# A change to a kernel

A Trainium2 kernel in Tile. Each change is traced through the code before it is run; then its result is given, and at the end why.

## The inputs

The reference program's inputs, by name, type and shape:

~~~text
x: float32 [1, 256, 1024]
ctx_4096: float32 [1, 4096, 1024]
L0_xattn_Wq: float32 [1536, 1024]
L0_xattn_Wk: float32 [384, 1024]
L0_xattn_Wv: float32 [384, 1024]
L0_xattn_Wo: float32 [1024, 1536]
L0_attn_w_q: float32 [1024, 1024]
L0_attn_w_k: float32 [1024, 1024]
L0_attn_w_v: float32 [1024, 1024]
L0_attn_w_out: float32 [1024, 1024]
L0_ffn_route_w: float32 [8, 1024]
L0_ffn_A: float32 [8, 16, 1024]
L0_ffn_Bw: float32 [8, 1024, 16]
L1_xattn_Wq: float32 [1024, 1024]
L1_xattn_Wk: float32 [1024, 256]
L1_xattn_Wv: float32 [1024, 256]
L1_xattn_Wo: float32 [1024, 1024]
L1_attn_Wq: float32 [1024, 1024]
L1_attn_Wk: float32 [1024, 256]
L1_attn_Wv: float32 [1024, 256]
L1_attn_Wo: float32 [1024, 1024]
L1_attn_cos: float32 [1024, 32]
L1_attn_sin: float32 [1024, 32]
L1_ffn_rmsnorm_weight: float32 [1024]
L1_ffn_Wg: float32 [2752, 1024]
L1_ffn_Wu: float32 [2752, 1024]
L1_ffn_Wd: float32 [1024, 2752]
~~~

## The kernel

This version passes the check below. Parts that the changes do not touch are left out, as marked.

~~~python
from contextlib import ExitStack
import concourse.bass as bass
import concourse.tile as tile
from concourse import mybir
from concourse.masks import make_identity
from concourse._compat import with_exitstack
F32 = mybir.dt.float32
F32R = mybir.dt.float32r
BF = mybir.dt.bfloat16
I32 = mybir.dt.int32
U32 = mybir.dt.uint32
AF = mybir.ActivationFunctionType
ALU = mybir.AluOpType
AX = mybir.AxisListType
PSUM = bass.MemoryType.PSUM
DRAM = bass.MemoryType.DRAM
D = 1024
NC8 = 8
Q = 256
# ... lines 20 to 22 left out
def f32(ap):
    return ap.bitcast(F32)
def plain(ap):
    return ap.bitcast(F32) if ap.dtype == F32R else ap
class K:
# ... lines 28 to 30 left out
    def load(self, dst, src):
        self.nc.sync.dma_start(out=plain(dst), in_=plain(src))
    def split(self, hi, lo, src, hi_eng="act", lo_eng="dve"):
# ... lines 34 to 40 left out
    def mm3(self, out, lh, ll, rh, rl, start, stop):
        mm = self.nc.tensor.matmul
        mm(out, lhsT=lh, rhs=rh, start=start, stop=False)
        mm(out, lhsT=lh, rhs=rl, start=False, stop=False)
        mm(out, lhsT=ll, rhs=rh, start=False, stop=stop)
def setup(k):
    nc, tc, ctx = k.nc, k.tc, k.ctx
    const = ctx.enter_context(tc.tile_pool(name="const", bufs=1))
    k.const = const
    k.ident = const.tile([128, 128], F32, name="ident")
# ... lines 51 to 54 left out
    k.st = {}
    k.dram = ctx.enter_context(tc.tile_pool(name="scratch", bufs=1, space=DRAM))
# ... lines 57 to 69 left out
def x_final(k, t, n):
    if n == 0:
        k.st[t] = k.const.tile([128, 2, 6], F32, tag=f"ln_st{t}", name=f"ln_st{t}", bufs=2)
# ... lines 73 to 83 left out
def transpose_split(k, ps, t, src, hi, lo, tag="ps"):
# ... lines 85 to 93 left out
def ln_transposed(k, sp, ps, xn, hi, lo, tag="ps"):
    for t in range(2):
        layernorm(k, sp, t, xn[:, t, :])
        transpose_split(k, ps, t, xn[:, t, :], hi, lo, tag)
# ... lines 98 to 100 left out
def l0_xattn(k):
# ... lines 102 to 111 left out
    with ExitStack() as ph:
        qp = ph.enter_context(tc.tile_pool(name="q0", bufs=1))
        qh = qp.tile([97, 16, Q], F32R, name="q0h")
        ql = qp.tile([96, 16, Q], F32R, name="q0l")
        with ExitStack() as pa:
            wst = pa.enter_context(tc.tile_pool(name="a_wst", bufs=3))
            cp = pa.enter_context(tc.tile_pool(name="a_ctx", bufs=2))
            wkp = pa.enter_context(tc.tile_pool(name="a_wk", bufs=1))
            wp = pa.enter_context(tc.tile_pool(name="a_w", bufs=1))
            op = pa.enter_context(tc.tile_pool(name="a_out", bufs=2))
            sm = pa.enter_context(tc.tile_pool(name="a_small", bufs=1))
# ... lines 123 to 129 left out
                p = ps.tile([128, 512], F32, tag="ps", name="q_ps")
# ... lines 131 to 166 left out
                    p = ps.tile([128, 512], F32, tag="ps", name="k_ps")
# ... lines 168 to 177 left out
            def max_row(j):
                mx = sm.tile([128, 8], F32, tag="mx", name="mx0", bufs=2)
# ... lines 180 to 183 left out
                        p = ps.tile([128, 512], F32, tag="ps", name="mt_ps")
# ... lines 185 to 189 left out
                p = ps.tile([128, 512], F32, tag="ps", name="mt_ps")
# ... lines 191 to 221 left out
                    p = ps.tile([128, 512], F32, tag="ps", name="v_ps")
# ... lines 223 to 231 left out
            kvw = kv_weights()
# ... lines 233 to 247 left out
            xn = cp.tile([128, 2, D], F32, tag="craw", name="xn")
# ... lines 249 to 264 left out
        with ExitStack() as pb:
            op = pb.enter_context(tc.tile_pool(name="b_o", bufs=1))
            wop = pb.enter_context(tc.tile_pool(name="b_wo", bufs=1))
            pp = pb.enter_context(tc.tile_pool(name="b_p", bufs=4))
# ... lines 269 to 273 left out
            sc = float(1.0 / 96.0 ** 0.5)
            parts = [(0, 9), (9, 9), (18, 8), (26, 8)]
            part_of = {t0 + i: n for n, (t0, c) in enumerate(parts) for i in range(c)}
            def kv_load(j, n):
# ... lines 278 to 283 left out
                for dst, src in ((kh[:, :c * 128], k0h[j, :, t0 * 128:(t0 + c) * 128]), (kl[:, :c * 128], k0l[j, :, t0 * 128:(t0 + c) * 128]),
                                 (vh[:, :c, :], v0h[j, :, t0:t0 + c, :]), (vl[:, :c, :], v0l[j, :, t0:t0 + c, :])):
                    q.dma_start(out=plain(dst), in_=plain(src))
                return kh, kl, vh, vl
            def scores(j, st, kv):
                kh, kl, vh, vl = kv
                c0 = (st - parts[part_of[st]][0]) * 128
# ... lines 291 to 297 left out
                eh = pp.tile([128, 2, 512], F32R, tag="eh", name="eh")
                e = pp.tile([128, 2, 512], F32, tag="e", name="e", bufs=2)
                el = pp.tile([128, 2, 512], F32R, tag="el", name="el")
                nc.scalar.activation(eh, p, AF.Exp, scale=sc)
                nc.scalar.activation(e, p, AF.Exp, scale=sc)
                nc.vector.tensor_tensor(el, e, f32(eh), ALU.subtract)
                return eh, el
            def av(o, st, kv, e):
                kh, kl, vh, vl = kv
                eh, el = e
                i = st - parts[part_of[st]][0]
                for u in range(2):
                    nc.tensor.matmul(o[:97, u, :], lhsT=vh[:, i, :], rhs=eh[:, u, :], start=st == 0, stop=False)
                    nc.tensor.matmul(o[:96, u, :], lhsT=vl[:, i, :], rhs=eh[:, u, :], start=False, stop=False)
                    nc.tensor.matmul(o[:97, u, :], lhsT=vh[:, i, :], rhs=el[:, u, :], start=False, stop=st == NT - 1)
            def wo_load(j, n):
                raw = wop.tile([128, 3, 512], F32, tag="wor", name="wor", bufs=1)
                k.load(raw, ap["wo0"][j][:, :, n * 512:(n + 1) * 512])
                wh = wop.tile([128, 3, 512], F32R, tag="woh", name="woh", bufs=2)
                wl = wop.tile([128, 3, 512], F32R, tag="wol", name="wol", bufs=2)
                k.split(wh, wl, raw, lo_eng="pool")
                return wh, wl
            def finish(j, o, ws):
                os_ = op.tile([97, 4, Q], F32, tag="os", name="os")
                nc.scalar.copy(os_.rearrange("p h q -> p (h q)"), o[:97].rearrange("p u q -> p (u q)"))
                yield
                d = psx.tile([128, 512], F32, tag="x", name="den")
                for c in range(8):
                    nc.tensor.transpose(d[:, c:c + 1], os_[96:97, c // 2, (c % 2) * 128:(c % 2 + 1) * 128], k.ident[96:97, 96:97])
# ... lines 327 to 329 left out
                at = op.tile([128, 3, Q], F32, tag="at", name="at")
                for u in range(2):
                    b = psx.tile([128, 512], F32, tag="x", name="bc")
                    for c in range(4):
                        nc.tensor.matmul(b[:96, c * 128:(c + 1) * 128], lhsT=rc[:, 4 * u + c:4 * u + c + 1].to_broadcast([128, 96]),
                                         rhs=k.ident, start=True, stop=True)
                    for v in range(2):
                        h = 2 * u + v
                        for r0 in (0, 32, 64):
                            c, r1 = divmod(96 * h + r0, 128)
                            nc.vector.tensor_tensor(at[r1:r1 + 32, c, :], os_[r0:r0 + 32, h, :], b[r0:r0 + 32, v * Q:(v + 1) * Q], ALU.mult)
                        yield
                ah = op.tile([128, 3, Q], F32R, tag="ah", name="ah")
                al = op.tile([128, 3, Q], F32R, tag="al", name="al")
                k.split(ah, al, at)
                yield
                for n in range(2):
                    wh, wl = ws[n]
                    for t in range(2):
                        p = psx.tile([128, 512], F32, tag="x", name="xo")
                        for c in range(3):
                            k.mm3(p, ah[:, c, t * 128:(t + 1) * 128], al[:, c, t * 128:(t + 1) * 128],
                                  wh[:, c, :], wl[:, c, :], c == 0, c == 2)
                        xs = k.x[:, t, n * 512:(n + 1) * 512]
                        nc.vector.tensor_tensor(xs, xs, p, ALU.add)
# ... lines 355 to 360 left out
            steps = [(j, st) for j in range(4) for st in range(NT)]
# ... lines 362 to 365 left out
            for n in range(len(steps) + 2):
                if n < len(steps):
                    j, st = steps[n]
                    if (j, st) == (3, 0):
# ... lines 370 to 373 left out
                    kn = (j, part_of[st])
                    if kn not in kvs:
                        kvs[kn] = kv_load(*kn)
                    pend.append((j, st, kvs[kn], scores(j, st, kvs[kn])))
                if n >= 2:
# ... lines 379 to 383 left out
                    if pst in (18, 22):
                        wo.append(wo_load(pj, len(wo)))
# ... lines 386 to 393 left out
class SecondPass:
    def __init__(self, k, es):
        self.k, self.es = k, es
    def begin(self):
# ... lines 398 to 404 left out
        k.load(raw[:, :, :128], k.ap["wkb"][0])
        k.split(self.wkh, self.wkl, raw[:, :, :128], lo_eng="pool")
        raw = self.raw()
        k.load(raw, k.ap["wv1"][0])
        k.split(self.wvh, self.wvl, raw, lo_eng="pool")
# ... lines 410 to 416 left out
    def pieces(self, fp, fps):
        k, nc = self.k, self.k.nc
        for b in range(NB):
            s0 = b * BLK
            raw = self.raw()
            k.load(raw, k.ap["ctx"][b])
            ch, cl = [], []
            for u in range(4):
                h = fp.tile([128, 2, BLK], F32R, tag="f_ch", name="f_ch", bufs=6)
                l = fp.tile([128, 2, BLK], F32R, tag="f_cl", name="f_cl", bufs=6)
                k.split(h, l, raw[:, 2 * u:2 * u + 2, :], lo_eng="pool")
                ch.append(h)
                cl.append(l)
# ... lines 430 to 436 left out
            nc.scalar.copy(kf, p[:, :BLK])
            nc.scalar.copy(kh, kf)
            nc.gpsimd.tensor_tensor(kl, kf, f32(kh), ALU.subtract)
            k.load(k.k1h[128:256, s0:s0 + BLK], kh)
            k.load(k.k1l[128:256, s0:s0 + BLK], kl)
            v = fp.tile([128, 2, 8, 32], F32, tag="f_v", name="f_v", bufs=2)
            for t in range(2):
                p = fps.tile([128, 512], F32, tag="fps", name="f_vps")
                for c in range(8):
                    yield
                    k.mm3(p[:, :256], ch[c // 2][:, c % 2, t * 128:(t + 1) * 128], cl[c // 2][:, c % 2, t * 128:(t + 1) * 128],
                          self.wvh[:, c, :], self.wvl[:, c, :], c == 0, c == 7)
                nc.scalar.copy(v[:, t], p[:, :256].rearrange("p (g d) -> p g d", g=8))
            for t in range(2):
                k.load(k.v1[:, :, 2 * b + t, :].rearrange("g p d -> p g d"), v[:, t])
def proj(k, ps, xh, xl, t, wh, wl, n):
    p = ps.tile([128, 512], F32, tag="ps", name="proj")
    for c in range(8):
        k.mm3(p[:, :n], xh[:, c, t * 128:(t + 1) * 128], xl[:, c, t * 128:(t + 1) * 128], wh[:, c, :], wl[:, c, :], c == 0, c == 7)
    return p[:, :n]
def weights(k, wp, src, n=256, lo_eng="both"):
    raw = wp.tile([128, 8, n], F32, tag="w_raw", name="w_raw", bufs=2)
    k.load(raw, src)
    wh = wp.tile([128, 8, n], F32R, tag="w_hi", name="w_hi", bufs=2)
    wl = wp.tile([128, 8, n], F32R, tag="w_lo", name="w_lo", bufs=2)
    for u in range(2):
# ... lines 463 to 473 stand in the diff
        if c % 2:
            x_final(k, t, c // 2)
def masks(k):
    nc = k.nc
    k.identb = k.const.tile([128, 128], BF, name="identb")
    nc.vector.tensor_copy(k.identb, k.ident)
    z = k.const.tile([128, 128], F32, name="mask_f")
    nc.gpsimd.memset(z, 0.0)
# ... lines 482 to 516 stand in the diff
    for n in range(3):
        p = ps.tile([128, 4, 128], F32, tag="ps", name="pt")
        for i in range(4):
            nc.tensor.transpose(p[:, i], pr[:, i, n * 128:(n + 1) * 128], k.ident)
        if n == 1:
# ... lines 522 to 528 stand in the diff
        mm(o[r0:r0 + d, c0 + 128:c0 + 256], lhsT=v[:, 0, :], rhs=pt[:, 1, i], start=True, stop=False)
        mm(o[r0:r0 + d, c0 + 128:c0 + 256], lhsT=v[:, 1, :], rhs=pt[:, 2, i], start=False, stop=True)
class Later:
    def __init__(self, lag):
        self.lag, self.held = lag, []
    def add(self, f):
        self.held.append(f)
        if len(self.held) > self.lag:
            self.run()
    def run(self):
        f = self.held.pop(0)
        if f is not None:
            f()
    def flush(self):
        while self.held:
            self.run()
def rope(k, sp, p, d, cs, pairs):
    nc = k.nc
    n = 256 // d
    pv = p.rearrange("p (h d) -> p h d", d=d)
    a = sp.tile([128, n, d], F32, tag="r_a", name="r_a", bufs=2)
    b = sp.tile([128, n, d], F32, tag="r_b", name="r_b", bufs=2)
    r = sp.tile([128, 256], F32, tag="r_o", name="r_o", bufs=2 if d == 64 else 4)
    nc.vector.tensor_tensor(a, pv, cs[:, 0, :].unsqueeze(1).to_broadcast([128, n, d]), ALU.mult)
    for to, fr in pairs:
        nc.vector.tensor_tensor(b[:, :, to], pv[:, :, fr], cs[:, 1, to].unsqueeze(1).to_broadcast([128, n, d // 2]), ALU.mult)
    nc.gpsimd.tensor_tensor(r, a.rearrange("p h d -> p (h d)"), b.rearrange("p h d -> p (h d)"), ALU.add)
    return r
def l0_attn(k, wp, sp, ps):
    nc, ap = k.nc, k.ap
    xn = sp.tile([128, 2, D], F32, tag="xn", name="xn1")
    xh = sp.tile([128, 8, Q], F32R, tag="xh", name="xh1")
    xl = sp.tile([128, 8, Q], F32R, tag="xl", name="xl1")
    ln_transposed(k, sp, ps, xn, xh, xl)
    cs = sp.tile([128, 2, 2, 64], F32, name="cs0")
    k.load(cs, ap["rope0"])
    qT = sp.tile([128, 8, Q], F32, tag="qT", name="qT")
    kT = sp.tile([128, 8, Q], F32, tag="kT", name="kT")
    v = sp.tile([128, 2, D], F32, tag="xn", name="v0")
    ah = sp.tile([128, 8, Q], F32R, tag="xh", name="ah1")
    al = sp.tile([128, 8, Q], F32R, tag="xl", name="al1")
    pairs = ((slice(0, 64, 2), slice(1, 64, 2)), (slice(1, 64, 2), slice(0, 64, 2)))
    later = Later(1)
    def rows(dst, g, t, r):
        def turn():
            p = ps.tile([128, 2, 128], F32, tag="ps", name="qt")
            for u in range(2):
                nc.tensor.transpose(p[:, u], r[:, u * 128:(u + 1) * 128], k.ident)
            nc.scalar.copy(dst[:, 2 * g:2 * g + 2, t * 128:(t + 1) * 128], p)
        return turn
    for g in range(4):
        for nm, dst in (("wq2", qT), ("wk2", kT)):
            wh, wl = weights(k, wp, ap[nm][g])
            for t in range(2):
                later.add(rows(dst, g, t, rope(k, sp, proj(k, ps, xh, xl, t, wh, wl, 256), 64, cs[:, t], pairs)))
        wh, wl = weights(k, wp, ap["wv2"][g])
        for t in range(2):
# ... lines 586 to 606 stand in the diff
    values(*last)
    out_proj(k, ps, wp, ap["wo2"], ah, al)
def l0_ffn(k, wp, sp, ps):
    nc, ap = k.nc, k.ap
    mm = nc.tensor.matmul
    ra = sp.tile([128, 8, 136], F32, tag="c_pt", name="ra", bufs=2)
    k.load(ra, ap["ra"])
    bw = sp.tile([128, D], F32, tag="kT", name="bw")
    k.load(bw, ap["bw"])
    it = sp.tile([128, 8], F32, name="it")
    nc.gpsimd.iota(it, pattern=[[1, 8]], base=0, channel_multiplier=0, allow_small_or_imprecise_dtypes=True)
    xn = sp.tile([128, 2, D], F32, tag="xn", name="xn2")
    xt = sp.tile([128, 8, Q], F32, tag="qT", name="xt2")
    ln_transposed(k, sp, ps, xn, xt, None)
    whT = sp.tile([128, 2, 128], F32, name="whT")
    for t in range(2):
        p = ps.tile([128, 512], F32, tag="ps", name="ra_ps")
        for c in range(8):
            mm(p[:, :136], lhsT=xt[:, c, t * 128:(t + 1) * 128], rhs=ra[:, c, :], start=c == 0, stop=c == 7)
        lg = sp.tile([128, 136], F32, tag="lg", name="lg", bufs=2)
        nc.scalar.copy(lg, p[:, :136])
# ... lines 628 to 634 left out
        nc.vector.tensor_scalar(rw, it, fi, m8[:, 0:1], ALU.is_equal, ALU.mult)
        wh = sp.tile([128, 8, 16], F32, tag="wh", name="wh", bufs=2)
        nc.vector.tensor_tensor(wh, lg[:, 8:136].rearrange("p (e r) -> p e r", r=16),
                                rw.unsqueeze(2).to_broadcast([128, 8, 16]), ALU.mult)
        p = ps.tile([128, 512], F32, tag="ps", name="wh_ps")
        nc.tensor.transpose(p[:, :128], wh.rearrange("p e r -> p (e r)"), k.ident)
        nc.scalar.copy(whT[:, t, :], p[:, :128])
        for n in range(2):
            p = ps.tile([128, 512], F32, tag="ps", name="bw_ps")
            mm(p, lhsT=whT[:, t, :], rhs=bw[:, n * 512:(n + 1) * 512], start=True, stop=True)
            xs = k.x[:, t, n * 512:(n + 1) * 512]
            nc.vector.tensor_tensor(xs, xs, p, ALU.add)
            x_final(k, t, n)
class L1Cross:
    NS = CTX // 128
    def __init__(self, k, es):
        self.k = k
        tc = k.tc
        self.qp = es.enter_context(tc.tile_pool(name="d_q", bufs=1))
        self.psm = es.enter_context(tc.tile_pool(name="d_psm", bufs=2, space=PSUM))
        self.psx = es.enter_context(tc.tile_pool(name="d_psx", bufs=1, space=PSUM))
        self.qs = self.qp.tile([97, 8, 4, Q], F32R, name="qs")
        self.kst = []
        self.ks = {}
        for i in range(2):
            self.new_kst(self.qp)
    def new_kst(self, pool):
        t = pool.tile([97, CTX], F32R, name=f"kst{len(self.kst)}")
        self.k.nc.gpsimd.memset(f32(t[96:97, :]), 1.0)
        self.kst.append(t)
    def keys(self, g):
        k = self.k
        kk = self.kst[g % 3]
        for r0, src in ((0, k.k1h), (32, k.k1l), (64, k.k1h)):
            k.load(kk[r0:r0 + 32, :], src[32 * g:32 * g + 32, :])
        self.ks[g] = kk
    def queries(self):
        k, nc, qs = self.k, self.k.nc, self.qs
        with ExitStack() as e2:
            sp = e2.enter_context(k.tc.tile_pool(name="d_x", bufs=1))
            ps = e2.enter_context(k.tc.tile_pool(name="d_xps", bufs=2, space=PSUM))
            xn = sp.tile([128, 2, D], F32, name="xn3")
            xh = sp.tile([128, 8, Q], F32R, name="xh3")
            xl = sp.tile([128, 8, Q], F32R, name="xl3")
            ln_transposed(k, sp, ps, xn, xh, xl)
            for g in range(8):
                wh, wl = weights(k, sp, k.ap["wq3"][g], 128)
                p = ps.tile([128, 512], F32, tag="ps", name="q_ps")
                for c in range(8):
                    k.mm3(p[:, :Q], wh[:, c, :], wl[:, c, :], xh[:, c, :], xl[:, c, :], c == 0, c == 7)
                for j in range(4):
                    pj = p[32 * j:32 * j + 32, :Q]
                    nc.scalar.copy(qs[0:32, g, j, :], pj)
                    nc.vector.tensor_tensor(qs[64:96, g, j, :], pj, f32(qs[0:32, g, j, :]), ALU.subtract)
                nc.vector.tensor_copy(qs[32:64, g, :, :], f32(qs[0:32, g, :, :]))
    def maxima(self, g):
        k, nc, qs = self.k, self.k.nc, self.qs
        part = self.qp.tile([128, 8, 8], F32, tag="part", name="part", bufs=2)
        for jt in range(8):
            j, t = divmod(jt, 2)
            for sb in range(8):
                p = self.psm.tile([128, 512], F32, tag="ps", name="mx_ps")
                nc.tensor.matmul(p, lhsT=qs[0:96, g, j, t * 128:(t + 1) * 128], rhs=self.ks[g][0:96, sb * 512:(sb + 1) * 512],
                                 start=True, stop=True)
                nc.vector.tensor_reduce(part[:, jt, sb:sb + 1], p, AX.X, ALU.max)
                if jt < 7 or sb < 7:
                    yield
        mx = self.qp.tile([128, 8], F32, tag="mx", name="mx1", bufs=2)
        nc.vector.tensor_reduce(mx, part, AX.X, ALU.max)
        p = self.psx.tile([128, 512], F32, tag="x", name="mt")
        nc.tensor.transpose(p[:8, :128], mx, k.ident)
        mrow = self.qp.tile([8, 128], F32R, tag="mrow", name="mrow1", bufs=2)
        nc.vector.tensor_scalar(mrow, p[:8, :128], -1.0, None, ALU.mult)
        ms = k.dram.tile([8, 128], F32R, name=f"m_l1_{g}")
        k.load(ms, mrow)
        k.load(qs[96:97, g].rearrange("o j q -> o (j q)"), ms.rearrange("(o c) q -> o (c q)", o=1))
        yield
    def attention(self):
        k, nc, qs = self.k, self.k.nc, self.qs
        mm = nc.tensor.matmul
        sc = float(32.0 ** -0.5)
        NS = self.NS
        with ExitStack() as es:
            tc = k.tc
            pp = es.enter_context(tc.tile_pool(name="d_p", bufs=1, side="right"))
            wp = es.enter_context(tc.tile_pool(name="d_w", bufs=2, side="right"))
            pss = es.enter_context(tc.tile_pool(name="d_pss", bufs=2, space=PSUM, side="right"))
            pso = es.enter_context(tc.tile_pool(name="d_pso", bufs=1, space=PSUM, side="right"))
            self.new_kst(pp)
            vst = [pp.tile([128, NS, 33], F32, name=f"vst{i}") for i in range(2)]
            for v in vst:
                nc.gpsimd.memset(v[:, :, 32:33], 1.0)
            def values(g):
                vv = vst[g % 2]
                k.load(vv[:, :, 0:32], k.v1[g])
                return vv
            def wo_load(g):
                raw = wp.tile([128, D], F32, tag="wor", name="wor")
                k.load(raw, k.ap["wo3"][g])
                wh = wp.tile([128, D], F32R, tag="woh", name="woh")
                wl = wp.tile([128, D], F32R, tag="wol", name="wol")
                k.split(wh, wl, raw, lo_eng="pool")
                return wh, wl
            def finish(g, o, wh, wl):
                os_ = pp.tile([128, 512], F32, tag="os", name="os1")
                for u in range(2):
                    nc.scalar.copy(os_[64 * u:64 * u + 33], o[64 * u:64 * u + 33])
                yield
                rc = pp.tile([128, 8], F32, tag="rc", name="rc3")
                for u, pool, tag in ((0, self.psx, "x"), (1, self.psm, "ps")):
                    d = pool.tile([128, 512], F32, tag=tag, name="den3")
                    r = 64 * u + 32
                    for c in range(4):
                        nc.tensor.transpose(d[:, c:c + 1], os_[r:r + 1, c * 128:(c + 1) * 128], k.ident[r:r + 1, r:r + 1])
# ... lines 749 to 751 left out
                for t in range(2):
                    for j in range(4):
                        mm(b[32 * j:32 * j + 32, t * 128:(t + 1) * 128], lhsT=rc[:, 2 * j + t:2 * j + t + 1].to_broadcast([128, 32]),
                           rhs=k.ident, start=True, stop=True)
                at = pp.tile([128, Q], F32, tag="at", name="at")
                for j in range(4):
                    u, v = divmod(j, 2)
                    nc.vector.tensor_tensor(at[32 * j:32 * j + 32, :], os_[64 * u:64 * u + 32, v * Q:(v + 1) * Q],
                                            b[32 * j:32 * j + 32, :Q], ALU.mult)
                yield
                ah = pp.tile([128, Q], F32R, tag="ah", name="ah3")
                al = pp.tile([128, Q], F32R, tag="al", name="al3")
                k.split(ah, al, at)
                yield
                for t in range(2):
                    for n in range(2):
# ... lines 768 to 771 left out
                        k.mm3(p, ah[:, t * 128:(t + 1) * 128], al[:, t * 128:(t + 1) * 128],
                              wh[:, n * 512:(n + 1) * 512], wl[:, n * 512:(n + 1) * 512], True, True)
                        xs = k.x[:, t, n * 512:(n + 1) * 512]
                        nc.vector.tensor_tensor(xs, xs, p, ALU.add)
# ... lines 776 to 778 left out
            vv = values(0)
            fin = iter(())
            for g in range(8):
                kk = self.ks[g]
# ... lines 783 to 786 left out
                def av(st, e):
                    for u in range(2):
                        mm(o[64 * u:64 * u + 33, :], lhsT=vv[:, st, :], rhs=e[:, u, :], start=st == 0, stop=st == NS - 1)
                pend = []
                done = 0
                for st in range(0, NS + 2, 2):
                    new = []
                    for s_ in (st, st + 1) if st < NS else ():
                        p = pss.tile([128, 2, 512], F32, tag="s", name="s3")
                        for u in range(2):
                            mm(p[:, u, :], lhsT=kk[:, s_ * 128:(s_ + 1) * 128], rhs=qs[:, g, 2 * u:2 * u + 2, :], start=True, stop=True)
                        e = pp.tile([128, 2, 512], F32, tag="e", name="e3", bufs=4)
                        nc.scalar.activation(e, p, AF.Exp, scale=sc)
                        new.append((s_, e))
                        while done < min(64, 64 * (s_ - 1) / 26):
                            next(mu, None)
                            done += 1
                    for x in pend:
                        av(*x)
                    pend = new
                    if st:
                        next(fin, None)
                    if st == 20:
                        wo = wo_load(g)
                for _ in mu:
                    pass
                if g < 7:
                    vv = values(g + 1)
                fin = finish(g, o, *wo)
                next(fin)
            for _ in fin:
# ... lines 818 to 882 stand in the diff
    nc = k.nc
    s = pool.tile([128, n], F32, tag=tag + "_s", name=tag + "_s", bufs=2)
    r = pool.tile([128, n], F32, tag=tag + "_r", name=tag + "_r", bufs=2)
    nc.vector.tensor_scalar(s, am, 1.0 / 127.0, 1e-8, ALU.mult, ALU.max)
    nc.vector.reciprocal(r, s)
    return s, r
class QuantWeights:
    def __init__(self, k):
        self.k = k
        k.wgT = k.dram.tile([11, 128, 8, 256], BF, name="wgT")
        k.wuT = k.dram.tile([11, 128, 8, 256], BF, name="wuT")
        k.wdT = k.dram.tile([8, 128, 22, 128], BF, name="wdT")
        k.wsg = k.dram.tile([22 * 128], F32, name="wsg")
        k.wsu = k.dram.tile([22 * 128], F32, name="wsu")
        k.wsd = k.dram.tile([D], F32, name="wsd")
        k.magic = k.const.tile([128, 1], F32, name="magic")
        k.nc.vector.memset(k.magic, MAGIC)
        self.todo = []
        for src, dst, ws in (("wg", k.wgT, k.wsg), ("wu", k.wuT, k.wsu)):
            for i in range(11):
                self.todo.append(lambda src=src, dst=dst, ws=ws, i=i: self.up_pair(k.ap[src], dst, ws, i))
        for i in range(8):
            self.todo.append(lambda i=i: self.down_rows(k.ap["wd"], k.wdT, k.wsd, i))
# ... lines 906 to 908 left out
    def step(self):
        while True:
            if self.gen is None:
# ... lines 912 to 919 left out
    def between(self):
        while self.gen is not None:
# ... lines 922 to 925 left out
    def raw(self, src, n, w):
        t = self.pool.tile([128, D], F32, tag=self.tag, name="qw_raw")
        self.k.load(t[:n, :w], src)
# ... lines 929 to 931 left out
    def absmax(self, am, t, n, w):
        self.k.nc.vector.tensor_reduce(am[:n], t[:n, :w], AX.X, ALU.max, apply_absolute_value=True)
    def scales(self, am, n, dst):
        nc = self.k.nc
        s, r = self.tmp([128, 1], "s"), self.tmp([128, 1], "r")
        nc.vector.tensor_scalar(s[:n], am[:n], 1.0 / 127.0, 1e-8, ALU.mult, ALU.max)
        nc.vector.reciprocal(r[:n], s[:n])
        self.k.load(dst.rearrange("(p o) -> p o", o=1), s[:n])
        return r
    def ints(self, t, r, n, w, dst):
        nc = self.k.nc
        nb = (w + 127) // 128
        nc.scalar.activation(t[:n, :w], t[:n, :w], AF.Identity, bias=self.k.magic[:n], scale=r[:n])
        q = self.tmp([128, D], "q", BF, 3)
        if n < 128 or w < nb * 128:
            nc.gpsimd.memset(q, 0.0)
        nc.vector.tensor_scalar(q[:n, :w], t[:n, :w], MAGIC, None, ALU.subtract)
        nc.sync.dma_start_transpose(out=dst, in_=q[:, :nb * 128])
    def up_pair(self, src, dst, ws, i):
        qt = self.tmp([128, 8, 256], "t", BF)
        for u in range(2):
            r0 = i * 256 + u * 128
            n = min(128, II - r0)
            t = self.raw(src[r0:r0 + n, :], n, D)
            am = self.tmp([128, 1], "am")
            self.absmax(am, t, n, D)
            r = self.scales(am, n, ws[r0:r0 + n])
            yield
            self.ints(t, r, n, D, qt[:, :, u * 128:(u + 1) * 128])
            if u == 1:
                self.k.nc.sync.dma_start(out=dst[i], in_=qt)
            yield
    def down_rows(self, src, dst, ws, i):
        ams = self.tmp([128, 3], "am3")
        ts = []
        cols = [(c, min(D, II - c)) for c in range(0, II, D)]
        for n, (c, w) in enumerate(cols):
            ts.append(self.raw(src[i * 128:(i + 1) * 128, c:c + w], 128, w))
            self.absmax(ams[:, n:n + 1], ts[n], 128, w)
            yield
        am = self.tmp([128, 1], "am")
        self.k.nc.vector.tensor_reduce(am, ams, AX.X, ALU.max)
        r = self.scales(am, 128, ws[i * 128:(i + 1) * 128])
        for t, (c, w) in zip(ts, cols):
            qt = self.tmp([128, 8, 128], "t", BF)
            nb = (w + 127) // 128
            self.ints(t, r, 128, w, qt[:, :nb, :])
            self.k.nc.sync.dma_start(out=dst[i, :, c // 128:c // 128 + nb, :], in_=qt[:, :nb, :])
            yield
def quantize(k, pool, y, q, r):
    nc = k.nc
    nc.scalar.activation(y, y, AF.Identity, bias=k.magic, scale=r)
    nc.vector.tensor_scalar(q, y, MAGIC, None, ALU.subtract)
def ffn_consts(k, pool):
    def bc(src, n, name):
        t = pool.tile([128, n], F32, name=name)
        k.load(t, src[0:n].partition_broadcast(128))
        return t
# ... lines 990 to 996 stand in the diff
        mv = moments(k, sp, t)
# ... lines 998 to 1004 stand in the diff
        nc.vector.tensor_tensor(am, am, f, ALU.mult)
        st, r = scale_of(k, wgp, am, 1, "a5")
        nc.vector.tensor_tensor(r, r, f, ALU.mult)
# ... lines 1008 to 1014 stand in the diff
    return qT, s
# ... lines 1016 to 1024 stand in the diff
    ws = {}
# ... lines 1026 to 1033 stand in the diff
        c0 = c * 512
        n = min(512, II - c0)
        pg = ps.tile([128, 512], F32, tag="ps", name="pg")
        pu = ps.tile([128, 512], F32, tag="ps", name="pu")
        for i in range(2 * c, min(2 * c + 2, 11)):
            if i not in ws:
                up_weights(i)
            o = (i - 2 * c) * 256
            m = min(256, n - o)
            for w, p in zip(ws[i], (pg, pu)):
# ... lines 1044 to 1050 stand in the diff
        nc.vector.scalar_tensor_tensor(up[:, :n], pu[:, :n], s[t], wsu[:, c0:c0 + n], ALU.mult, ALU.mult)
        nc.scalar.activation(sg[:, :n], gt[:, :n], AF.Silu)
        hh = h[:, t, c0:c0 + n]
        nc.vector.tensor_tensor(hh, up[:, :n], sg[:, :n], ALU.mult)
        nc.vector.tensor_reduce(pm[:, t, c:c + 1], hh, AX.X, ALU.max, apply_absolute_value=True)
# ... lines 1056 to 1065 stand in the diff
    for t in range(2):
        am2 = sp.tile([128, 1], F32, tag="am6", name="am6", bufs=2)
        nc.vector.tensor_reduce(am2, pm[:, t], AX.X, ALU.max)
        s2, r2 = scale_of(k, sp, am2, 1, "b5")
        for c in range(6):
            c0 = c * 512
            n = min(512, II - c0)
            quantize(k, sp, h[:, t, c0:c0 + n], hq[:, t, c0:c0 + n], r2)
            p = ps.tile([128, 4, 128], F32, tag="ps", name="ht5")
            nb = (n + 127) // 128
            for i in range(nb):
                m = min(128, n - i * 128)
                mm(p[:m, i], lhsT=hq[:, t, c0 + i * 128:c0 + i * 128 + m], rhs=k.identb, start=True, stop=True)
            for a, b, m in ((0, n // 128, 128), (n // 128, nb, n % 128)):
                if b > a:
                    nc.scalar.copy(hT[:m, 4 * c + a:4 * c + b, t * 128:(t + 1) * 128], p[:m, a:b])
        for n in range(2):
            p = ps.tile([128, 512], F32, tag="ps", name="dn")
            for i in range(22):
                m = min(128, II - i * 128)
                mm(p, lhsT=hT[:m, i, t * 128:(t + 1) * 128], rhs=wd[:m, 4 * n:4 * n + 4, i, :], start=i == 0, stop=i == 21)
            os_ = o[:, t, n * 512:(n + 1) * 512]
            nc.vector.scalar_tensor_tensor(os_, p, s2, wsd[:, n * 512:(n + 1) * 512], ALU.mult, ALU.mult)
            nc.vector.tensor_tensor(os_, os_, k.x[:, t, n * 512:(n + 1) * 512], ALU.add)
            k.load(out[t * 128:(t + 1) * 128, n * 512:(n + 1) * 512], os_)
@with_exitstack
def kernel_body(ctx, tc, ap, out, upto=9):
# ... lines 1093 to 1099 left out
    with ExitStack() as tail:
        with ExitStack() as ec:
            with ef:
                second = k.second.blocks()
                with ExitStack() as es:
                    wp = es.enter_context(tc.tile_pool(name="c_w", bufs=1))
                    sp = es.enter_context(tc.tile_pool(name="c_sb", bufs=1))
                    ps = es.enter_context(tc.tile_pool(name="c_ps", bufs=2, space=PSUM))
                    if upto > 0:
                        l0_attn(k, wp, sp, ps)
                    if upto > 1:
                        l0_ffn(k, wp, sp, ps)
# ... lines 1112 to 1120 left out
            if upto > 3:
                ew = ExitStack()
                wp = ew.enter_context(tc.tile_pool(name="e_w", bufs=1, side="right"))
                kvw = [weights(k, wp, ap[n][0], lo_eng="pool") for n in ("wk4", "wv4")]
            if upto > 2:
                cross.attention()
        if upto > 3:
            wgp = tail.enter_context(tc.tile_pool(name="e_wg", bufs=1))
            ps = tail.enter_context(tc.tile_pool(name="e_ps", bufs=4, space=PSUM))
            with tc.tile_pool(name="e_sb", bufs=1) as sp:
                l1_attn(k, wp, sp, ps, kvw)
                if upto > 4:
                    rw, *consts = ffn_consts(k, wgp)
                    qT, s = ffn_input(k, sp, wgp, ps, rw)
            ew.close()
            if upto > 4:
                wgp2 = tail.enter_context(tc.tile_pool(name="e_wg2", bufs=1, side="right"))
                with tc.tile_pool(name="e_f", bufs=1) as sp:
                    l1_ffn(k, wgp, wgp2, sp, ps, consts, qT, s, out)
# ... lines 1140 to 1142 left out
def pack(inputs):
# ... lines 1144 to 1156 left out
    f["wo0"] = np.ascontiguousarray(a["L0_xattn_Wo"].T.reshape(4, 3, 128, D).transpose(0, 2, 1, 3))
# ... lines 1158 to 1166 left out
    ra = np.concatenate([a["L0_ffn_route_w"], a["L0_ffn_A"].reshape(128, D)], axis=0)
    f["ra"] = chunks(ra.T, 136)[0]
    f["bw"] = np.ascontiguousarray(a["L0_ffn_Bw"].transpose(0, 2, 1).reshape(128, D))
    f["wq3"] = chunks(a["L1_xattn_Wq"], 128)
    f["wo3"] = np.ascontiguousarray(a["L1_xattn_Wo"].reshape(8, 128, D))
    for n, m in (("wq4", "Wq"), ("wk4", "Wk"), ("wv4", "Wv"), ("wo4", "Wo")):
        f[n] = chunks(a["L1_attn_" + m], 256)
    f["cos1"] = np.ascontiguousarray(a["L1_attn_cos"][:Q])
    f["sin1"] = np.ascontiguousarray(a["L1_attn_sin"][:Q])
# ... lines 1176 to 1179 left out
def kernel(**inputs):
# ... lines 1181 to 1188 left out
    out = nc.dram_tensor("out_0_dram", (Q, D), F32, kind="ExternalOutput").ap()
# ... lines 1190 to 1192 left out
    return r.results[0]["out_0_dram"].reshape(1, Q, D)
~~~

## The check

Each version is built for the chip and then run in the instruction-level simulator with its race detector on. The run must end, and the outputs must be finite and agree with the reference within bounds. A version can fail by a data race, a semaphore race, a deadlock, NaN or inf, wrong values, a read of memory that it has not written, or a refusal by the build. The simulator fills memory that was never written with NaN and refuses most reads of bytes that still belong to an earlier tile. Tile gives a tile its slot at its first write; tiles of one tag take their slots in the order in which the code first writes them, while other ready work may be reordered; a deadlock over slots is found when the kernel is built.

## Change 1, to the kernel above

~~~diff
--- before.py
+++ after.py
@@ -463,11 +463,11 @@
         v = slice(4 * u, 4 * u + 4)
         k.split(wh[:, v], wl[:, v], raw[:, v], lo_eng=("pool", "dve")[u] if lo_eng == "both" else lo_eng)
     return wh, wl
-def out_proj(k, ps, wp, src, ah, al):
+def out_proj(k, ps, wp, src, ah, al, lo_eng="pool"):
     ws = {}
     for c, t in ((0, 0), (0, 1), (1, 0), (1, 1), (2, 0), (3, 0), (2, 1), (3, 1)):
         if c not in ws:
-            ws[c] = weights(k, wp, src[c], lo_eng="pool")
+            ws[c] = weights(k, wp, src[c], lo_eng=lo_eng)
         p = proj(k, ps, ah, al, t, *ws[c], 256)
         xs = k.x[:, t, c * 256:(c + 1) * 256]
         k.nc.vector.tensor_tensor(xs, xs, p, ALU.add)
@@ -482,35 +482,32 @@
     nc.gpsimd.affine_select(z, z, pattern=[[-1, 128]], compare_op=ALU.is_ge, fill=-1e30, base=0, channel_multiplier=1)
     k.maskb = k.const.tile([128, 128], BF, name="maskb")
     nc.vector.tensor_copy(k.maskb, z)
-def causal_softmax(k, sp, ps, heads, sc):
+def causal_softmax(k, sp, ps, score, sc):
     nc = k.nc
-    mm = nc.tensor.matmul
     mx = sp.tile([128, 2, 4], F32, tag="c_mx", name="c_mx", bufs=2)
     nb = sp.tile([128, 2, 4], F32, tag="c_nb", name="c_nb", bufs=2)
     sm = sp.tile([128, 2, 4], F32, tag="c_sm", name="c_sm", bufs=2)
     pr = sp.tile([128, 4, 384], F32, tag="c_p", name="c_p", bufs=2)
     ss = []
-    for i, (q, kk, v) in enumerate(heads):
-        s = ps.tile([128, 384], F32, tag="s", name="sc", bufs=4)
+    for u in range(2):
+        s = ps.tile([128, 2, 2, 256], F32, tag="s", name="sc", bufs=2)
         ss.append(s)
-        for n, (t, kt) in enumerate(((0, 0), (1, 0), (1, 1))):
-            dst = s[:, n * 128:(n + 1) * 128]
-            mm(dst, lhsT=q[:, t * 128:(t + 1) * 128], rhs=kk[:, kt * 128:(kt + 1) * 128], start=True, stop=t != kt)
-            if t == kt:
-                mm(dst, lhsT=k.identb, rhs=k.maskb, start=False, stop=True)
-        nc.vector.tensor_reduce(mx[:, 0, i:i + 1], s[:, 0:128], AX.X, ALU.max)
-        nc.vector.tensor_reduce(mx[:, 1, i:i + 1], s[:, 128:384], AX.X, ALU.max)
-    nc.vector.tensor_scalar(nb, mx, -sc, None, ALU.mult)
-    for i, s in enumerate(ss):
-        nc.scalar.activation(pr[:, i, 0:128], s[:, 0:128], AF.Exp, bias=nb[:, 0, i:i + 1], scale=sc, accum_out=sm[:, 0, i:i + 1])
-        nc.scalar.activation(pr[:, i, 128:384], s[:, 128:384], AF.Exp, bias=nb[:, 1, i:i + 1], scale=sc, accum_out=sm[:, 1, i:i + 1])
+        for i in range(2):
+            score(2 * u + i, s[:, i])
+        for t in range(2):
+            nc.vector.tensor_reduce(mx[:, t, 2 * u:2 * u + 2], s[:, :, t, :128 * (t + 1)], AX.X, ALU.max)
+        nc.vector.tensor_scalar(nb[:, :, 2 * u:2 * u + 2], mx[:, :, 2 * u:2 * u + 2], -sc, None, ALU.mult)
+    for i in range(4):
+        for t in range(2):
+            nc.scalar.activation(pr[:, i, 128 * t:128 + 256 * t], ss[i // 2][:, i % 2, t, :128 * (t + 1)], AF.Exp,
+                                 bias=nb[:, t, i:i + 1], scale=sc, accum_out=sm[:, t, i:i + 1])
     rc = sp.tile([128, 2, 4], F32, tag="c_rc", name="c_rc", bufs=2)
     nc.vector.reciprocal(rc, sm)
     for i in range(4):
         nc.vector.tensor_scalar(pr[:, i, 0:128], pr[:, i, 0:128], rc[:, 0, i:i + 1], None, ALU.mult)
         nc.vector.tensor_scalar(pr[:, i, 128:384], pr[:, i, 128:384], rc[:, 1, i:i + 1], None, ALU.mult)
     return pr
-def causal_values(k, sp, ps, heads, pr, avd):
+def causal_values(k, sp, ps, vs, pr, avd):
     nc = k.nc
     mm = nc.tensor.matmul
     pt = sp.tile([128, 3, 4, 128], F32, tag="c_pt", name="c_pt", bufs=2)
@@ -522,7 +519,7 @@
             nc.vector.tensor_copy(pt[:, n], p)
         else:
             nc.scalar.copy(pt[:, n], p)
-    for i, (q, kk, v) in enumerate(heads):
+    for i, v in enumerate(vs):
         o, r0, c0 = avd(i)
         d = v.shape[2]
         mm(o[r0:r0 + d, c0:c0 + 128], lhsT=v[:, 0, :], rhs=pt[:, 0, i], start=True, stop=True)
@@ -586,21 +583,24 @@
             nc.scalar.copy(v[:, t, g * 256:(g + 1) * 256], proj(k, ps, xh, xl, t, wh, wl, 256))
             later.add(None)
     later.flush()
-    def heads(g):
-        hs = []
-        for i in range(4):
-            h = 4 * g + i
-            r0 = 64 * (h % 2)
-            hs.append((qT[r0:r0 + 64, h // 2, :], kT[r0:r0 + 64, h // 2, :], v[:, :, h * 64:(h + 1) * 64]))
-        return hs
+    def score(g, i, s):
+        h = 4 * g + i
+        r0 = 64 * (h % 2)
+        q, kk = qT[r0:r0 + 64, h // 2, :], kT[r0:r0 + 64, h // 2, :]
+        for t, kt in ((0, 0), (1, 0), (1, 1)):
+            dst = s[:, t, kt * 128:(kt + 1) * 128]
+            nc.tensor.matmul(dst, lhsT=q[:, t * 128:(t + 1) * 128], rhs=kk[:, kt * 128:(kt + 1) * 128], start=True, stop=t != kt)
+            if t == kt:
+                nc.tensor.matmul(dst, lhsT=k.identb, rhs=k.maskb, start=False, stop=True)
     def values(g, pr):
         ot = ps.tile([128, 2, 256], F32, tag="ps", name="ot")
-        causal_values(k, sp, ps, heads(g), pr, lambda i: (ot.rearrange("p u q -> p (u q)"), 64 * (i % 2), 256 * (i // 2)))
+        vs = [v[:, :, h * 64:(h + 1) * 64] for h in range(4 * g, 4 * g + 4)]
+        causal_values(k, sp, ps, vs, pr, lambda i: (ot.rearrange("p u q -> p (u q)"), 64 * (i % 2), 256 * (i // 2)))
         nc.scalar.copy(ah[:, 2 * g:2 * g + 2, :], ot)
         nc.vector.tensor_tensor(al[:, 2 * g:2 * g + 2, :], ot, f32(ah[:, 2 * g:2 * g + 2, :]), ALU.subtract)
     last = None
     for g in range(4):
-        pr = causal_softmax(k, sp, ps, heads(g), 0.125)
+        pr = causal_softmax(k, sp, ps, lambda i, s: score(g, i, s), 0.125)
         if last is not None:
             values(*last)
         last = (g, pr)
@@ -818,65 +818,62 @@
                 pass
 def l1_attn(k, wp, sp, ps, kvw):
     nc, ap = k.nc, k.ap
-    xn = sp.tile([128, 2, D], F32, tag="xn", name="xn4")
     xh = sp.tile([128, 8, Q], F32R, tag="xh", name="xh4")
     xl = sp.tile([128, 8, Q], F32R, tag="xl", name="xl4")
-    ln_transposed(k, sp, ps, xn, xh, xl)
-    cs = sp.tile([128, 2, 2, 32], F32, name="cs1")
-    k.load(cs[:, :, 0, :], ap["cos1"].rearrange("(t p) d -> p t d", p=128))
-    k.load(cs[:, :, 1, :], ap["sin1"].rearrange("(t p) d -> p t d", p=128))
-    nc.vector.tensor_scalar(cs[:, :, 1, 0:16], cs[:, :, 1, 0:16], -1.0, None, ALU.mult)
-    pairs = ((slice(0, 16), slice(16, 32)), (slice(16, 32), slice(0, 16)))
-    qT = sp.tile([128, 8, Q], F32, tag="qT", name="qT4")
-    kT = sp.tile([128, 8, Q], F32, tag="kT", name="kT4")
+    qs = sp.tile([96, 32, Q], F32R, tag="qs", name="qs4")
+    ks = sp.tile([96, 8, Q], F32R, tag="ks", name="ks4")
     v = sp.tile([128, 2, 256], F32, name="v4")
-    later = Later(2)
-    def key_rows(t, r):
-        rr = sp.tile([128, 8, 4, 32], F32, tag="rr", name="rr", bufs=2)
-        nc.vector.tensor_copy(rr, r.rearrange("p (g d) -> p g d", g=8).unsqueeze(2).to_broadcast([128, 8, 4, 32]))
-        def turn():
-            for u in range(2):
-                p = ps.tile([128, 4, 128], F32, tag="ps", name="kt4")
-                for i in range(4):
-                    nc.tensor.transpose(p[:, i], rr[:, 4 * u + i].rearrange("p j d -> p (j d)"), k.ident)
-                nc.scalar.copy(kT[:, 4 * u:4 * u + 4, t * 128:(t + 1) * 128], p)
-        return turn
-    def query_rows(g, t, r):
-        def turn():
-            p = ps.tile([128, 2, 128], F32, tag="ps", name="qt4")
-            for u in range(2):
-                nc.tensor.transpose(p[:, u], r[:, u * 128:(u + 1) * 128], k.ident)
-            nc.scalar.copy(qT[:, 2 * g:2 * g + 2, t * 128:(t + 1) * 128], p)
-        return turn
-    wh, wl = kvw[0]
-    for t in range(2):
-        later.add(key_rows(t, rope(k, sp, proj(k, ps, xh, xl, t, wh, wl, 256), 32, cs[:, t], pairs)))
-    wh, wl = kvw[1]
-    for t in range(2):
-        nc.scalar.copy(v[:, t, :], proj(k, ps, xh, xl, t, wh, wl, 256))
-        later.add(None)
-    for g in range(4):
-        wh, wl = weights(k, wp, ap["wq4"][g])
+    with k.tc.tile_pool(name="e_proj", bufs=1) as pp:
+        xn = pp.tile([128, 2, D], F32, tag="xn", name="xn4")
+        ln_transposed(k, pp, ps, xn, xh, xl)
+        cs = pp.tile([128, 2, 2, 32], F32, name="cs1")
+        k.load(cs[:, :, 0, :], ap["cos1"].rearrange("(t p) d -> p t d", p=128))
+        k.load(cs[:, :, 1, :], ap["sin1"].rearrange("(t p) d -> p t d", p=128))
+        nc.vector.tensor_scalar(cs[:, :, 1, 0:16], cs[:, :, 1, 0:16], -1.0, None, ALU.mult)
+        pairs = ((slice(0, 16), slice(16, 32)), (slice(16, 32), slice(0, 16)))
+        later = Later(2)
+        def rows(w, t, dst, his, lo):
+            r = rope(k, pp, proj(k, ps, xh, xl, t, *w, 256), 32, cs[:, t], pairs).rearrange("p (h d) -> p h d", d=32)
+            st = pp.tile([128, 8, 3, 32], F32R, tag="st", name="st", bufs=3)
+            nc.vector.tensor_copy(st[:, :, his, :], r.unsqueeze(2).to_broadcast([128, 8, 2, 32]))
+            nc.gpsimd.tensor_tensor(st[:, :, lo, :], r, f32(st[:, :, 0, :]), ALU.subtract)
+            def turn():
+                for u in range(2):
+                    p = ps.tile([128, 4, 128], F32, tag="ps", name="st_t")
+                    for i in range(4):
+                        nc.tensor.transpose(p[:96, i], f32(st[:, 4 * u + i]).rearrange("p s d -> p (s d)"), k.ident)
+                    nc.scalar.copy(dst[:, 4 * u:4 * u + 4, t * 128:(t + 1) * 128], p[:96])
+            later.add(turn)
         for t in range(2):
-            later.add(query_rows(g, t, rope(k, sp, proj(k, ps, xh, xl, t, wh, wl, 256), 32, cs[:, t], pairs)))
-    later.flush()
+            rows(kvw[0], t, ks, slice(0, 3, 2), 1)
+        for t in range(2):
+            nc.scalar.copy(v[:, t, :], proj(k, ps, xh, xl, t, *kvw[1], 256))
+            later.add(None)
+        for c in range(4):
+            w = weights(k, wp, ap["wq4"][c])
+            for t in range(2):
+                rows(w, t, qs[:, 8 * c:8 * c + 8], slice(0, 2), 2)
+        later.flush()
     ah = sp.tile([128, 8, Q], F32R, tag="xh", name="ah4")
     al = sp.tile([128, 8, Q], F32R, tag="xl", name="al4")
-    def heads(g):
-        return [(qT[32 * j:32 * j + 32, g, :], kT[32 * j:32 * j + 32, g, :], v[:, :, g * 32:(g + 1) * 32]) for j in range(4)]
-    def values(g, pr):
-        ot = ps.tile([128, 256], F32, tag="ps", name="ot4")
-        causal_values(k, sp, ps, heads(g), pr, lambda i: (ot, 32 * i, 0))
-        nc.scalar.copy(ah[:, g, :], ot)
-        nc.vector.tensor_tensor(al[:, g, :], ot, f32(ah[:, g, :]), ALU.subtract)
-    last = None
-    for g in range(8):
-        pr = causal_softmax(k, sp, ps, heads(g), float(32.0 ** -0.5))
-        if last is not None:
-            values(*last)
-        last = (g, pr)
-    values(*last)
-    out_proj(k, ps, wp, ap["wo4"], ah, al)
+    def score(g, i, s):
+        for t in range(2):
+            nc.tensor.matmul(s[:, t], lhsT=qs[:, 4 * g + i, t * 128:(t + 1) * 128], rhs=ks[:, g, :], start=True, stop=False)
+            nc.tensor.matmul(s[:, t, t * 128:(t + 1) * 128], lhsT=k.identb, rhs=k.maskb, start=False, stop=True)
+    with k.tc.tile_pool(name="e_att", bufs=1) as pp:
+        def values(g, pr):
+            ot = ps.tile([128, 256], F32, tag="ps", name="ot4")
+            causal_values(k, pp, ps, [v[:, :, g * 32:(g + 1) * 32]] * 4, pr, lambda i: (ot, 32 * i, 0))
+            nc.scalar.copy(ah[:, g, :], ot)
+            nc.vector.tensor_tensor(al[:, g, :], ot, f32(ah[:, g, :]), ALU.subtract)
+        last = None
+        for g in range(8):
+            pr = causal_softmax(k, pp, ps, lambda i, s: score(g, i, s), float(32.0 ** -0.5))
+            if last is not None:
+                values(*last)
+            last = (g, pr)
+        values(*last)
+    out_proj(k, ps, wp, ap["wo4"], ah, al, "both")
 MAGIC = 12582912.0
 II = 2752
 def scale_of(k, pool, am, n, tag):
@@ -990,7 +987,7 @@
     return bc(k.ap["rmsw"], D, "rmsw_b"), bc(k.wsg, II, "wsg_b"), bc(k.wsu, II, "wsu_b"), bc(k.wsd, D, "wsd_b")
 def ffn_input(k, sp, wgp, ps, rw):
     nc = k.nc
-    q = sp.tile([128, 2, D // 2], F32, tag="kT", name="q5").bitcast(BF)
+    q = sp.tile([128, 2, D // 2], F32, tag="ks", name="q5").bitcast(BF)
     qT = wgp.tile([128, 8, Q], BF, name="qT5")
     s = []
     for t in range(2):
@@ -998,7 +995,7 @@
         ms = sp.tile([128, 1], F32, tag="ms5", name="ms5", bufs=2)
         nc.vector.tensor_scalar(ms, mv[:, 1:2], 1.0 + 1e-6, None, ALU.mult)
         f = rsqrt(k, sp, ms, 1e-11)
-        y = sp.tile([128, D], F32, tag="qT", name="y5")
+        y = sp.tile([128, D], F32, tag="qs", name="y5")
         nc.vector.scalar_tensor_tensor(y, k.x[:, t, :], mv[:, 0:1], rw, ALU.subtract, ALU.mult)
         am = sp.tile([128, 1], F32, tag="am5", name="am5", bufs=2)
         nc.vector.tensor_reduce(am, y, AX.X, ALU.max, apply_absolute_value=True)
@@ -1008,7 +1005,7 @@
         s.append(st)
         for g in range(2):
             quantize(k, sp, y[:, g * 512:(g + 1) * 512], q[:, t, g * 512:(g + 1) * 512], r)
-            p = ps.tile([128, 4, 128], F32, tag="s", name="qt5", bufs=4)
+            p = ps.tile([128, 4, 128], F32, tag="s", name="qt5", bufs=2)
             for c in range(4):
                 nc.tensor.matmul(p[:, c], lhsT=q[:, t, (4 * g + c) * 128:(4 * g + c + 1) * 128], rhs=k.identb, start=True, stop=True)
             nc.scalar.copy(qT[:, 4 * g:4 * g + 4, t * 128:(t + 1) * 128], p)
@@ -1016,9 +1013,8 @@
 def l1_ffn(k, wgp, wgp2, sp, ps, consts, qT, s, out):
     nc, ap = k.nc, k.ap
     mm = nc.tensor.matmul
-    EARLY = 4
-    early = sp.tile([128, 22, 512], F32, tag="wd", name="early")
-    wd = None
+    EARLY = 5
+    early = sp.tile([128, 11264], F32, tag="wd", name="early")
     wsg, wsu, wsd = consts
     h = sp.tile([128, 2, II], F32, name="h5")
     pm = sp.tile([128, 2, 6], F32, name="pm5")
@@ -1026,8 +1022,8 @@
     def up_weights(i):
         ws[i] = []
         for src, tag in ((k.wgT, "wg"), (k.wuT, "wu")):
-            first, n = (wgp2, 2) if i in (4, 5) else (wgp, 4)
-            w = first.tile([128, 8, 256], BF, tag=tag, name=tag + "5", bufs=n)
+            pool, n = (wgp2, 5) if 2 <= i < 7 else (wgp, 2)
+            w = pool.tile([128, 8, 256], BF, tag=tag, name=tag + "5", bufs=n)
             nc.sync.dma_start(out=w, in_=src[i])
             ws[i].append(w)
     def gate_up(u, c, t):
@@ -1044,7 +1040,7 @@
                 for d in range(8):
                     mm(p[:, o:o + m], lhsT=qT[:, d, t * 128:(t + 1) * 128], rhs=w[:, d, :m], start=d == 0, stop=d == 7)
         if u < EARLY:
-            gt, up, sg = (early[:, 3 * u + x] for x in range(3))
+            gt, up, sg = (early[:, (3 * u + x) * 512:(3 * u + x + 1) * 512] for x in range(3))
         else:
             gt, up, sg = (sp.tile([128, 512], F32, tag=x, name=x, bufs=2) for x in ("gt", "up", "sg"))
         nc.vector.scalar_tensor_tensor(gt[:, :n], pg[:, :n], s[t], wsg[:, c0:c0 + n], ALU.mult, ALU.mult)
@@ -1056,10 +1052,11 @@
     order = [(0, 0), (1, 0), (0, 1), (1, 1), (2, 0), (2, 1), (3, 0), (3, 1), (4, 0), (5, 0), (4, 1), (5, 1)]
     for n, (c, t) in enumerate(order):
         gate_up(n, c, t)
+        if n == EARLY:
+            wd = sp.tile([128, 11264], F32, tag="wd", name="wd").bitcast(BF).rearrange("p (r i d) -> p r i d", r=8, i=22)
         if n >= EARLY:
-            if wd is None:
-                wd = sp.tile([128, 22, 512], F32, tag="wd", name="wd").bitcast(BF).rearrange("p i (r d) -> p r i d", r=8)
-            nc.sync.dma_start(out=wd[:, n - 4], in_=k.wdT[n - 4])
+            for r in range(n - EARLY, n - EARLY + 1 if n < 11 else 8):
+                nc.sync.dma_start(out=wd[:, r], in_=k.wdT[r])
     hq = sp.tile([128, 2, II], BF, name="hq")
     hT = sp.tile([128, 22, Q], BF, name="hT")
     o = sp.tile([128, 2, D], F32, name="o5")
~~~

### Trace

1. The diff, in order.
- `out_proj` takes `lo_eng`.
- `causal_softmax` takes a `score` callback. Its PSUM tag `s` goes from four [128,384] tiles to two [128,2,2,256] tiles.
- `causal_values` takes `vs`.
- `l0_attn` replaces `heads` by `score`.
- `l1_attn` drops `qT`, `kT`, `rr`. It adds `qs` [96,32,256], `ks` [96,8,256], pools `e_proj` and `e_att`, and tag `st` with 3 bufs.
- `ffn_input` moves `q5` and `y5` to tags `ks` and `qs`, and takes `qt5`, on tag `s`, from bufs=4 to bufs=2.
- `l1_ffn`: `EARLY` 4 to 5, `early`/`wd` become flat [128,11264], and `wd` is laid out r-major. Weights with `2 <= i < 7` go to `wgp2` (5 bufs per tag), the rest to `wgp` (2 per tag, was 4).

2. PSUM room for `s`. A tile is 2·2·256·4 = 4096 bytes, two banks, so two bufs take four banks. In `e_ps`, `ps` takes four, which makes eight in all. Before it was four one-bank tiles plus four. Each `s[:, i]` is 2048 bytes, one bank, so no matmul output crosses a bank.

3. Do the groups of one bank disturb each other? In `l0_attn` the order is (0,0) with its mask, then (1,0), then (1,1) with its mask. Each group ends before the next start. The Trainium skill's PSUM page says a start clears bits over the bank, not data, so finished sums stay. In `l1_attn`, `s[:, t]` is written over 256 columns with start=True. The mask then adds to columns `t*128:(t+1)*128`, whose bits that matmul just set. The t=1 start comes after the t=0 mask. The reads take 128 columns for t=0 and 256 for t=1, all written; columns 128:256 of t=0 hold unmasked scores that nobody reads.

4. Are the probabilities complete? `pr[:, i, 128 * t:128 + 256 * t]` is 0:128 for t=0 and 128:384 for t=1. The widths match 128 and 256, as before. `nb` is filled for columns 0:2 and then 2:4 before any exp reads it, and `sm` is filled in eight pieces before `reciprocal`.

5. The stacked operands. Keys write hi to slots 0 and 2 (`slice(0, 3, 2)`) and lo to 1; queries write hi to 0 and 1 and lo to 2. The 96-row contraction gives hi·hi + hi·lo + lo·hi, the three products of `mm3`. Head index: c=0,u=0,i=0 gives 0; c=3,u=1,i=3 gives 24+7 = 31; `score` reads `4 * g + i`, and key head g matches v columns g*32. The transpose yields `p[:96, i]` from 96 columns, which fits `dst`. All 96 rows of `qs` and `ks` are written for both t before `later.flush()` returns.

6. Can the three `st` bufs run out? With `Later(2)` two turns are held when a third `st` is written; `add` then runs the oldest, whose transposes free its slot before a fourth is written. The two `None` entries after the keys push both key turns out. This closes. The new GpSimd subtract reads only `r` and `st`, both in SBUF.

7. Reused tags in `ffn_input`. `q5` is 4096 bytes in a `ks` slot of 8192; `y5` is 4096 in a `qs` slot of 32768. The earlier readers are the score matmuls, all earlier in code, so the slots come free.

8. Space in `l1_ffn`, in bytes per partition. `e_f`: 45056 + 22016 + 64 + 11008 + 11264 + 8192 + 12288 + about 192 = 110080. `wgp`: 2·2·4096 = 16384, plus 30208 of consts, 4096 for `qT5` and 128, makes 50816. `wgp2`: 5·2·4096 = 40960. Sum 201856. With `k.x` (8192, if nothing else holds it) and the printed consts, about 1824, the total is near 211872, against about 208 KiB = 212992. It fits narrowly on the printed lines; some const lines are left out, so a refusal for space stays a possibility.

9. `early` and `wd`. For u=4 the last slice ends at (3·4+2+1)·512 = 7680, below 11264. `wd` is first written at n=5, after the last `early` user in code. The rows loaded are 0 at n=5, 1 at n=6, up to 5 at n=10, and 6 and 7 at n=11. All eight are written before `rhs=wd[:m, 4 * n:4 * n + 4, i, :]`; 8·22·128 = 22528 bf16 equals 11264 fp32.

10. Do the two `wgp` slots per tag suffice? The lines are `pool, n = (wgp2, 5) if 2 <= i < 7 else (wgp, 2)` and the order (0,0),(1,0),(0,1),(1,1),(2,0),(2,1),(3,0),(3,1),(4,0),(5,0),(4,1),(5,1). Weights 2 to 6 take five `wgp2` slots once each. In `wgp` the sequence is 0, 1, 7, 8, 9, 10.
- (0,0): 0 and 1 fill both slots; last read at (0,1).
- (3,0): 7 takes the slot of 0, free since (0,1).
- (4,0): 8 takes the slot of 1; 9 takes the slot of 7, whose last reader is (3,1), earlier in code.
- (5,0): 10 needs a slot. Both hold 8 and 9, and `ws[8]`, `ws[9]` are read again at (4,1), which follows (5,0).

11. Could (4,1) run ahead of (5,0) and free a slot? Its matmuls write new `pg` and `pu` tiles, tag `ps`. For c=5 the loop is `range(10, min(12, 11))`, so i=10 alone, and the first write to `pg` of (5,0) is a matmul reading `ws[10]`. Tiles of one tag are first written in code order, so `pg` of (4,1) cannot be first written until `pg` of (5,0) is. Free PSUM bufs do not change that order. The cycle: load of 10 waits for release of 8 or 9; release waits for the matmuls of (4,1); those wait for the first write of (5,0); that waits for the load of 10. In the old layout, `wgp` held 0,1,2,3,6,7,8,9,10 in four slots, and 10 took the slot of 6, last read at (3,1), so no cycle existed.

12. Weighing. The slot cycle depends on no timing and is met on every schedule when the kernel is built. The narrow space sum is only possible as a refusal. The attention rewrite traced clean. The forecast is a deadlock over the `wg`/`wu` slots at weight 10.

Verdict before the run: it deadlocks (chance of passing: 6 in 100).

### Result

The version deadlocked.

~~~text
DeadlockException: Deadlock detected!
Tile wg5_18532 (needed by I-18533, InstDMACopy from kernel.py::1027) is waiting for a slot of tag 'wg' of pool 'e_wg' (bufs=2); all of that tag's slots are held by wg5_18481, wg5_18501.
Tile wu5_18534 (needed by I-18535, InstDMACopy from kernel.py::1027) is waiting for a slot of tag 'wu' of pool 'e_wg' (bufs=2); all of that tag's slots are held by wu5_18483, wu5_18503.
If the tiles on a line above must be live at the same time, raise bufs= for their tag or give some of them another tag.
  line 1187, in kernel: with tile.TileContext(nc) as tc:
~~~

## Trying a fix

Steps 10 and 11 found this cycle. The message confirms it: wg5_18532, weight 10, waits on tag wg with bufs=2, held by wg5_18481 and wg5_18501, weights 8 and 9; tag wu matches. Weight 10 needs a slot already released, which the five of `wgp2` offer at unchanged space.

~~~diff
--- before.py
+++ after.py
@@ -1023,5 +1023,5 @@
         ws[i] = []
         for src, tag in ((k.wgT, "wg"), (k.wuT, "wu")):
-            pool, n = (wgp2, 5) if 2 <= i < 7 else (wgp, 2)
+            pool, n = (wgp2, 5) if 2 <= i < 7 or i == 10 else (wgp, 2)
             w = pool.tile([128, 8, 256], BF, tag=tag, name=tag + "5", bufs=n)
             nc.sync.dma_start(out=w, in_=src[i])
~~~

Weight 10 becomes the sixth tile of each tag in `wgp2` and takes a slot of weight 2 or 3, last read at (1,1). `wgp` then holds 0, 1, 7, 8, 9: 9 follows 7, last read at (3,1), so no wait points forward. Slot counts and bytes stay the same. What remains is a fault that the deadlock hid; the attention rewrite traced clean, so a pass is likely. Chance of passing: 88 in 100.

The patched version passed the check.

The run confirms that the build finds slots for all weights and that the outputs hold in the simulator; the patched version was not run on a chip. The patch cures the fault for the check: weight 10 no longer depends on the release of 8 or 9. It gives up no part of the change and adds no buffer. A third `wgp` slot per tag was another place, at 8192 more bytes, which step 8's estimate leaves no room for.

## Why change 1 failed

The deciding rule is the check's: tiles of one tag are first written in code order, so on `ps` trip (4,1) cannot run ahead of (5,0) to release a weight. Before the change four `wgp` slots per tag protected these lines: weight 10 took the slot of weight 6, last read at (3,1), before the load.

On a chip. The build stops while the instructions are being ordered, so no program exists and nothing reaches a chip.

The trace in hindsight. The forecast of a deadlock was right, and steps 10 and 11 decided it. Step 8's total leans on left-out const lines; its printed part recounts to 110080 + 50816 + 40960 = 201856. The space doubt is settled for the check, since the patched version keeps the same pools and bufs and builds. It also keeps the attention rewrite traced in steps 2 to 7, and its outputs pass.

To carry over. When a change cuts a ring's `bufs` or moves indices between rings, list the loads of each ring in trip order and check that each slot's last reader comes before the load that reuses it. A tile held for a later trip counts as live, and first writes on a shared PSUM tag keep that trip from running ahead when the first write of the trip before it reads the load that waits.
